# A change to a kernel

A Trainium2 kernel in raw Bass. Each change is traced through the code before it is run; then its result is given, and at the end why.

## The inputs

From the reference program:

~~~python
kernel_name = 'mk_gps_d1_gnn_r8_096f5d'
~~~

The reference program's inputs, by name, type and shape:

~~~text
x: float32 [1250, 512]
src: int32 [40000]
dst: int32 [40000]
L0_gnn_gate_W: float32 [512, 4]
L0_gnn_gate_b: float32 [4]
L0_gnn_Wl: float32 [4, 2, 512, 512]
L0_gnn_bl: float32 [4, 2, 512]
L0_gnn_Wr: float32 [4, 2, 512, 512]
L0_mix_ln1_g: float32 [2, 512]
L0_mix_ln1_b: float32 [2, 512]
L0_mix_ln2_g: float32 [2, 512]
L0_mix_ln2_b: float32 [2, 512]
L0_mix_Wq: float32 [2, 512, 512]
L0_mix_bq: float32 [2, 512]
L0_mix_Wk: float32 [2, 512, 512]
L0_mix_bk: float32 [2, 512]
L0_mix_Wv: float32 [2, 512, 512]
L0_mix_bv: float32 [2, 512]
L0_mix_Wo: float32 [2, 512, 512]
L0_mix_bo: float32 [2, 512]
L0_mix_proj: float32 [2, 256, 64]
L0_mix_W1: float32 [2, 512, 2048]
L0_mix_b1: float32 [2, 2048]
L0_mix_W2: float32 [2, 2048, 512]
L0_mix_b2: float32 [2, 512]
~~~

## The kernel

This version passes the check below. Parts that the changes do not touch are left out, as marked.

~~~python
from contextlib import ExitStack
import numpy as np
import concourse.bass as bass
from concourse import mybir
F32 = mybir.dt.float32
F32R = mybir.dt.float32r
F16 = mybir.dt.float16
BF16 = mybir.dt.bfloat16
I32 = mybir.dt.int32
ACT = mybir.ActivationFunctionType
ALU = mybir.AluOpType
X = mybir.AxisListType.X
MAX_REDUCE = bass.bass_isa.ReduceOp.max
N, D, E = 1250, 512, 40000
T = 10
P = N // T
K = D // 128
CHUNKS = ((0, 500), (500, 500), (1000, 250))
GROUPS3 = ((0, 4), (4, 8), (8, 10))
CE = 125
NC = E // CE
CQ, CR = 4, NC // 4
# ... lines 23 to 26 left out
GW = DG * T
# ... lines 28 to 32 left out
EXPERTS = 4
DEPTH, HEADS, DH, M = 2, 8, 64, 256
PAIRS = HEADS // 2
FF = 2048
FT = FF // 128
NORM = float(DH) ** -0.25
# ... lines 39 to 44 stand in the diff
class OnChip:
    pass
def tile(t):
    return slice(t * P, (t + 1) * P)
def emit_norm_stats(nc, vec, act_done, std_ready, seen, src, st, mv, rstd, std):
    for t in range(T):
        last = nc.vector.bn_stats(st[:, t, :], src[:, t, :])
    vec.drain()
    for t in range(T):
        last = nc.vector.bn_aggr(mv[:, t, :], st[:, t, :])
    last.then_inc(std_ready, 1)
    vec.wait_ge(act_done, seen)
    nc.vector.reciprocal(rstd[:], std[:])
    vec.drain()
def stage_normalise_and_index(nc, m, x, src, dst, xn_dram):
    with ExitStack() as ctx:
        def sb(name, shape, dt=F32):
            return ctx.enter_context(nc.sbuf_tensor(name, shape, dt))
        def sem(name):
            return ctx.enter_context(nc.semaphore(name))
        x_in = nc.alloc_sbuf_tensor_at("x_in", [P, T, D], F32, offset=m.at_parts)
        st = sb("st0", [P, T, 6])
        mv = sb("mv0", [P, T, 2])
        std = sb("std0", [P, T])
        rstd = sb("rstd0", [P, T])
        edge_i = sb("edge_i", [CR, 2, CQ, CE], I32)
        edge_f = sb("edge_f", [CR, 2, CQ, CE])
        src_tile = sb("src_tile", [CR, CQ, CE])
        src_row = sb("src_row", [CR, CQ, CE])
        key = sb("key", [CR, CQ, CE])
# ... lines 75 to 90 left out
        x_loaded = [sem("x_loaded0"), sem("x_loaded1")]
        edges_loaded = sem("edges_loaded")
        consts_made = sem("consts_made")
        ident_cleared = sem("ident_cleared")
        var_ready = sem("var_ready")
        std_made = sem("std_made")
        xn_ready = sem("xn_ready")
        xn_turned = sem("xn_turned")
        xnT_copied = sem("xnT_copied")
        keys_ready = sem("keys_ready")
        keys_turned = sem("keys_turned")
# ... lines 102 to 104 left out
        xv = x.rearrange("(t p) d -> p t d", p=P)
        H = T // 2
# ... lines 107 to 116 stand in the diff
            @block.gpsimd
            def _(pool):
                pool.memset(m.ident[:], 0.0).then_inc(ident_cleared, 1)
# ... lines 120 to 124 left out
                pool.iota(step_i[:], pattern=[[0, CQ], [-B, CR // B]], base=-B, channel_multiplier=1).then_inc(consts_made, 1)
# ... lines 126 to 129 left out
                pool.partition_all_reduce(ends_all[:], ends[:], CR, MAX_REDUCE).then_inc(ends_global, 1)
            @block.scalar
            def _(act):
                act.wait_ge(consts_made, 7)
                act.wait_ge(var_ready, 1)
                nc.scalar.activation(std[:], mv[:, :, 1], ACT.Sqrt, bias=m.eps_col[0:P, :]).then_inc(std_made, 1)
                for t in range(T):
                    act.wait_ge(xn_turned, t + 1)
                    nc.scalar.activation(m.xnT[:, :, tile(t)],
                                         m.ps[:, t % 4, 0:D // 128 * P].rearrange("p (k n) -> p k n", k=K),
                                         ACT.Copy).then_inc(xnT_copied, 1)
# ... lines 141 to 152 stand in the diff
                nc.vector.tensor_scalar(src_tile[:], edge_f[:, 0], float(P), None, ALU.is_ge)
                for k in range(2, T):
                    vec.drain()
                    nc.vector.scalar_tensor_tensor(src_tile[:], edge_f[:, 0], float(k * P), src_tile[:], ALU.is_ge, ALU.add)
                vec.drain()
                nc.vector.scalar_tensor_tensor(src_row[:], src_tile[:], -float(P), edge_f[:, 0], ALU.mult, ALU.add)
                nc.vector.scalar_tensor_tensor(key[:], edge_f[:, 1], float(T), src_tile[:], ALU.mult, ALU.add)\
                    .then_inc(keys_ready, 1)
# ... lines 161 to 181 left out
                for n in range(2):
                    nc.vector.tensor_reduce(ends[:, n, :], cand[:, n].rearrange("p q g -> p g q"), X, ALU.max)\
                        .then_inc(ends_local, 1) if n else \
# ... lines 185 to 190 stand in the diff
                nc.vector.tensor_scalar(rng[:, 0], rng[:, 0], float(NB - 1), None, ALU.min)
                vec.drain()
                nc.vector.tensor_tensor(rng[:, 1], ends_all[0:1, 1], rng[:, 0], ALU.subtract)
# ... lines 194 to 210 left out
                vec.wait_ge(keys_turned, 1)
                nc.vector.tensor_copy(m.src_rowT[:], m.ps[0:CE, 4, 0:NC])
                nc.vector.tensor_copy(m.keyT[:], m.ps[0:CE, 5, 0:NC])
# ... lines 214 to 219 stand in the diff
                        pe.wait_ge(xnT_copied, t - 3)
                    for k in range(K):
# ... lines 222 to 232 stand in the diff
        def sb(name, shape, dt):
            return ctx.enter_context(nc.sbuf_tensor(name, shape, dt))
        def sem(name):
            return ctx.enter_context(nc.semaphore(name))
# ... lines 237 to 253 left out
        with nc.Block() as block:
# ... lines 255 to 283 left out
            def _(pe):
                pe.sem_inc(slots_free, SLOTS)
                pe.wait_ge(zeroed, 1)
                with pe.Fori(0, NG // BANKS) as turn:
                    for bank in range(BANKS):
                        g = turn * BANKS + bank
                        acc = m.ps[0:P, bank, 0:GW]
# ... lines 291 to 305 left out
            def _(act):
                act.sem_inc(banks_free, BANKS)
                with act.Fori(0, NC // R // 2) as pair:
                    for half in range(2):
# ... lines 310 to 313 left out
                        nc.scalar.activation(row_hot[:, bass.ds(r * R, R), :], off_squared[:, half], ACT.Relu,
                                             bias=m.ones[0:CE, 0:1], scale=-1.0).then_inc(rows_ready, 1)
                with act.Fori(0, NG // BANKS) as turn:
                    for bank in range(BANKS):
                        g = turn * BANKS + bank
                        act.wait_ge(group_counted, g + 1)
                        act.wait_ge(group_counted, 1)
# ... lines 321 to 327 stand in the diff
        def sem(name):
            return ctx.enter_context(nc.semaphore(name))
        gw = sb("gw", [128, K, EXPERTS])
        gb = sb("gb", [P, EXPERTS])
        lg = sb("lg", [P, T, EXPERTS])
        top = sb("top", [P, T])
        total = sb("total", [P, T])
        gates = sb("gates", [P, EXPERTS, T])
        rank = sb("rank", [P, EXPERTS, T])
# ... lines 337 to 347 stand in the diff
        gate_exp = sem("gate_exp")
# ... lines 349 to 352 left out
        mean_high = sem("mean_high")
# ... lines 354 to 380 stand in the diff
                            for t in range(T):
                                last = nc.tensor.matmul(m.ps[0:P, 3, t:t + 1], deg_part[:, tile(t)], m.ones[0:P, 0:1],
                                                        start=True, stop=True)
                            last.then_inc(deg_summed, 1)
                        if n >= RING:
                            pe.wait_ge(mean_ready, n - RING + 1)
# ... lines 387 to 392 left out
            def _(act):
# ... lines 394 to 397 left out
                for n, (f, (c0, cn)) in enumerate(SUMS):
                    act.wait_ge(mean_ready, n + 1)
                    nc.scalar.activation(m.parts[:, MEAN, 0, f, c0:c0 + cn], mean[:, n % 2, 0:cn], ACT.Copy).then_inc(mean_high, 1)
            @block.gpsimd
            def _(pool):
# ... lines 403 to 405 left out
                for n, (f, (c0, cn)) in enumerate(SUMS):
                    pool.wait_ge(mean_high, n + 1)
                    pool.tensor_tensor(m.parts[:, MEAN, 1, f, c0:c0 + cn], mean[:, n % 2, 0:cn],
                                       m.parts[:, MEAN, 0, f, c0:c0 + cn].bitcast(F32), ALU.subtract).then_inc(mean_low, 1)
            @block.vector
            def _(vec):
                nc.vector.tensor_reduce(deg_part[:], m.adjT[:, :, 0:N].rearrange("p s d -> p d s"), X, ALU.add)\
# ... lines 413 to 419 stand in the diff
                vec.drain()
                nc.vector.tensor_tensor(lg[:], lg[:], top[:].unsqueeze(2).to_broadcast([P, T, EXPERTS]), ALU.subtract)\
# ... lines 422 to 435 stand in the diff
                for i, (d0, dn) in enumerate(CHUNKS):
                    nc.vector.tensor_reduce(top_chunk[:, i:i + 1], m.ps[0:1, i, 0:dn], X, ALU.max)
# ... lines 438 to 441 left out
                for n, (f, (c0, cn)) in enumerate(SUMS):
# ... lines 443 to 445 left out
                    nc.vector.tensor_tensor(mean[:, n % 2, 0:cn], m.ps[:, 4 + n % RING, 0:cn], inv_row[:, c0:c0 + cn],
                                            ALU.mult).then_inc(mean_ready, 1)
# ... lines 448 to 455 left out
                for e in range(EXPERTS):
# ... lines 457 to 464 left out
                    nc.vector.scalar_tensor_tensor(m.gate[:, e, :], rank[:, e, :], 1.5, gates[:, e, :], ALU.is_lt, ALU.mult)
def emit_split_product(nc, out, lhs, rhs, first, last):
    lhs_high, lhs_low = lhs
    rhs_high, rhs_low = rhs
# ... lines 469 to 477 stand in the diff
    ORDER = (("first", 0), ("first", 1), ("second", 0), ("first", 2), ("second", 1), ("second", 2))
    with ExitStack() as ctx:
        def sb(name, shape, dt=F32):
            return ctx.enter_context(nc.sbuf_tensor(name, shape, dt))
        def sem(name):
            return ctx.enter_context(nc.semaphore(name))
# ... lines 484 to 486 left out
        bl1 = sb("bl1", [128, EXPERTS * K])
        bl2 = sb("bl2", [P, D])
        BLOCK_BYTES, G_BYTES = K * D * 4, T * D * 4
        at_h = -(-nc.sbuf_base // 64) * 64
# ... lines 491 to 496 stand in the diff
        hT = place("hT", [128, 2, 2, K, CHUNKS[0][1]], F32R, at_h)
        w2 = place("w2", [128, 2, 2, K, D], F32R, at_g)
        w1 = place("w1", [128, 2, 2, K, D], F32R, at_w1)
        landing = place("w_landing", [128, LAND, K, D], F32, at_land)
        adj = place("adj", [P, T, N], F32R, m.at_parts)
        at_acc = m.at_parts + -(-T * N * 4 // 64) * 64
        acc = place("acc", [P, T, D], F32, at_acc)
        g_in = place("g_in", [P, G_RING, D], F32, at_acc + G_BYTES)
        assert at_acc + G_BYTES + G_RING * D * 4 <= m.at_parts + 4 * K * N * 4
# ... lines 506 to 520 stand in the diff
            sem("g_high"), sem("g_low"), sem("out_summed"), sem("out_read"), sem("out_added"), sem("gnn_stored"))
        TILES = [range(*c) for c in GROUPS3]
        with nc.Block() as block:
            @block.sync
            def _(sp):
                def load_block(n):
                    W, layer = (Wl, Wr)[n % 2], n // 2 % 2
                    if n >= LAND:
                        sp.wait_ge(w_split, n - LAND + 1)
                    sp.dma_start(landing[:, n % LAND], W[n // 4, layer].rearrange("(k p) n -> p k n", p=128)).then_inc(landed[n % LAND], 16)
                def store(e, c):
                    for t in TILES[c]:
                        sp.wait_ge(g_staged, e * T + t + 1 + 2)
                        sp.dma_start(g_dram[e, t], staged[:, t % 2, 0]).then_inc(g_stored[t % 2], 16)
                        sp.wait_ge(u_staged, e * T + t + 1 + 2)
                        sp.dma_start(u_dram[e, t], staged[:, t % 2, 1]).then_inc(u_stored[t % 2], 16)
                def load_g(e, t):
                    n = e * T + t
                    if n >= G_RING:
                        sp.wait_ge(g_low, n - G_RING + 1)
                    sp.dma_start(g_in[:, n % G_RING], g_dram[e, t]).then_inc(g_loaded[n % G_RING], 16)
                def load_u(e, t):
                    n = e * T + t
# ... lines 544 to 551 stand in the diff
                load_block(3)
                for e in range(EXPERTS):
                    if e:
                        sp.wait_ge(bl2_used, e)
                    sp.dma_start(bl2[:], bl[e, 1].partition_broadcast(P)).then_inc(bl2_loaded, 16)
# ... lines 557 to 560 left out
                    if e == LAST:
                        sp.wait_ge(h_summed, EXPERTS * HN)
                        sp.dma_start(adj[:].bitcast(F32), adj_dram).then_inc(adj_loaded, 16)
                        for n in range(2):
# ... lines 565 to 571 stand in the diff
                    store(e, 2)
# ... lines 573 to 581 stand in the diff
                            load_g(e + 1, t)
                sp.wait_ge(out_added, EXPERTS * T)
                sp.dma_start(gnn_dram.rearrange("(t p) d -> p t d", p=P), acc[:]).then_inc(gnn_stored, 16)
# ... lines 585 to 646 left out
            def _(act):
                def weight_high(block_n, e):
                    n = block_n % 2
                    act.wait_ge(landed[n], e * 32 + 16 * (block_n // 2 + 1))
                    dst = (w1, w2)[block_n // 2 % 2]
                    nc.scalar.activation(dst[:, n, 0], landing[:, n], ACT.Copy).then_inc(w_high, 1)
                def hidden(e, c):
                    c0, cn = CHUNKS[c]
                    for f in range(K):
                        n = c * K + f
                        act.wait_ge(h_summed, e * HN + (n + 1))
# ... lines 658 to 661 left out
                def stage_g(e, c):
                    for t in TILES[c]:
# ... lines 664 to 669 stand in the diff
                    for layer, c in ORDER:
                        if layer == "first":
# ... lines 672 to 677 stand in the diff
                    act.wait_ge(u_summed, e * T + T)
# ... lines 679 to 682 left out
                weight_high(1, 0)
# ... lines 684 to 696 stand in the diff
                    n = block_n % 2
                    pool.wait_ge(w_high, e * 4 + (block_n + 1))
                    dst = (w1, w2)[block_n // 2 % 2]
                    pool.tensor_tensor(dst[:, n, 1], landing[:, n], dst[:, n, 0].bitcast(F32), ALU.subtract).then_inc(w_split, 1)
                def expert(e, last):
                    weight_low(2, e)
                    weight_low(3, e)
                    for c, (c0, cn) in enumerate(CHUNKS):
                        for f in range(K):
                            n = c * K + f
                            pool.wait_ge(h_high, e * HN + (n + 1))
                            pool.tensor_tensor(hT[:, c % 2, 1, f, 0:cn], tmp[:, n % 2, 0:cn], hT[:, c % 2, 0, f, 0:cn].bitcast(F32),
                                               ALU.subtract).then_inc(h_low, 1)
# ... lines 710 to 725 left out
            def _(vec):
# ... lines 727 to 731 left out
                with vec.Fori(0, EXPERTS) as e:
                    for layer, c in ORDER:
# ... lines 734 to 739 left out
                        else:
                            if c == 0:
                                vec.wait_ge(bl2_loaded, e * 16 + 16)
                            for t in TILES[c]:
                                vec.wait_ge(u_summed, e * T + (t + 1))
                                vec.wait_ge(u_stored[t % 2], e * (16 * T // 2) + 16 * (t // 2 + 1))
                                nc.vector.tensor_tensor(staged[:, t % 2, 1], m.ps[0:P, 4 + t % 2 * 2 + 1, :], bl2[:], ALU.add)\
# ... lines 747 to 754 stand in the diff
                        vec.wait_ge(out_summed, n + 1)
                        vec.wait_ge(u_loaded[n % U_RING], 16 * (n // U_RING + 1))
                        nc.vector.scalar_tensor_tensor(o[:, t % 2, :], m.ps[0:P, t % 2, :], m.inv_col[:, t:t + 1], u_in[:, n % U_RING],
                                                       ALU.mult, ALU.add).then_inc(out_read, 1)
                        vec.drain()
# ... lines 760 to 766 stand in the diff
    W1 = [4 + 2 * b for b in range(QUARTERS)]
    W2 = [5 + 2 * b for b in range(QUARTERS)]
    SLOT = [0, 1, 0, 1] + [0, 1, 2, 3] * (QUARTERS // 2)
    VW = DH + 1
    OUT_TILES = 512 // (2 * VW)
    CW = 6 * K + FT
    xm = m.xm
    with ExitStack() as ctx:
        def sb(name, shape, dt=F32):
            return ctx.enter_context(nc.sbuf_tensor(name, shape, dt))
        def sem(name):
            return ctx.enter_context(nc.semaphore(name))
# ... lines 779 to 792 left out
        st = sb("st1", [P, T, 6])
        mv = sb("mv1", [P, T, 2])
        std = sb("std1", [P, T])
        rstd = sb("rstd1", [P, T])
# ... lines 797 to 804 left out
        eps_feature = sb("eps_feature", [128, 1])
# ... lines 806 to 818 stand in the diff
        kp = place("kp", [P, 2, T, D], F32, at_kp)
        landing = place("landing", [128, K, D], F32, at_kp + 2 * SLOT_BYTES)
        v = place("v", [P, T, HEADS, VW], F32, at_v)
        o = place("o", [P, T, D], F32, at_o)
        z = o
# ... lines 824 to 830 stand in the diff
        var_ready, std_made, z_ready, y_turned = sem("var_ready1"), sem("std_made1"), sem("z_ready"), sem("y_turned")
# ... lines 832 to 841 left out
        wo_summed, wo_added, h_summed, ff_summed, ff_added = (
# ... lines 843 to 847 left out
        HQ = K * len(CHUNKS)
# ... lines 849 to 856 left out
        assert sorted(t for tiles in FEATURES_AT for t in tiles) == list(range(T)) and len(FEATURES_AT) == T + 2
        OUT_GROUPS = [(t, min(t + OUT_TILES, T)) for t in range(0, T, OUT_TILES)]
        NOG = PAIRS * len(OUT_GROUPS)
# ... lines 860 to 866 stand in the diff
                for i in range(DEPTH):
                    blocks = [w[a][i] for a in ("Wq", "Wk", "Wv", "Wo")]
                    for b in range(QUARTERS):
                        blocks += [w["W1"][i, :, b * D:(b + 1) * D], w["W2"][i, b * D:(b + 1) * D, :]]
                    for n, a in enumerate(blocks):
# ... lines 872 to 875 left out
                        sp.dma_start(landing[:], a.rearrange("(k p) n -> p k n", p=128)).then_inc(w_landed, 16)
                        if n == WQ:
# ... lines 878 to 880 left out
                            for c in range(2):
                                sp.dma_start(proj[:, :, c, :], pv).then_inc(proj_loaded, 16)
                            if i:
# ... lines 884 to 889 stand in the diff
                    return slots[SLOT[n]]
                def turn_rows(i, half):
                    for n, (k, (t0, t1)) in enumerate(TURNS):
# ... lines 893 to 1139 left out
            def _(vec):
# ... lines 1141 to 1145 left out
                    last = nc.vector.memset(halves[h * DH:(h + 1) * DH, h:h + 1], 0.5)
                last.then_inc(halves_ready, 1)
# ... lines 1148 to 1154 stand in the diff
                        nc.vector.bn_stats(st[:, t, :], xm[:, t, :])
                    vec.drain()
                    for t in range(t0, t1):
                        last = nc.vector.bn_aggr(mv[:, t, :], st[:, t, :])
                    last.then_inc(var_ready, 1)
                    vec.wait_ge(std_made, i * 6 + (half * 3 + g + 1))
                    nc.vector.reciprocal(rstd[:, t0:t1], std[:, t0:t1])
                    vec.drain()
                    for t in range(t0, t1):
                        nc.vector.tensor_scalar(z[:, t, :], xm[:, t, :], mv[:, t, 0:1], rstd[:, t:t + 1],
                                                ALU.subtract, ALU.mult).then_inc(z_ready, 1)
# ... lines 1166 to 1168 left out
                with vec.Fori(0, DEPTH) as i:
# ... lines 1170 to 1194 left out
                    for b in ATTENTION:
                        jk, jf = keys_of(b), features_of(b)
                        for s in range(T + 2):
# ... lines 1198 to 1216 left out
                            if b >= 0 and 0 <= t < T and (t % OUT_TILES == OUT_TILES - 1 or t == T - 1):
# ... lines 1218 to 1220 left out
                                ov = m.ps[0:P, 4 + group % 2, 0:n * 2 * VW].rearrange("p (t h c) -> p t h c", h=2, c=VW)
# ... lines 1222 to 1246 left out
                    for b in range(QUARTERS):
# ... lines 1248 to 1250 left out
                        for t in range(T):
                            vec.wait_ge(ff_summed, i * FT_ALL + (b * T + t + 1))
                            nc.vector.tensor_tensor(xm[:, t, :], xm[:, t, :], m.ps[0:P, t % 2, :], ALU.add).then_inc(ff_added, 1)
                        vec.drain()
            @block.gpsimd
            def _(pool):
                def weight_low(i, n):
                    pool.wait_ge(w_high, i * BLOCKS + n + 1)
                    pool.tensor_tensor(slots[SLOT[n]][:, 1], landing[:], slots[SLOT[n]][:, 0].bitcast(F32), ALU.subtract).then_inc(w_split, 1)
# ... lines 1260 to 1266 stand in the diff
                        split_low(i, n, yT[:, 1, k, t0 * P:t1 * P], yT[:, 0, k, t0 * P:t1 * P], (t1 - t0) * P)
                    weight_low(i, WK)
                    pool.wait_ge(rows_loaded, i * 48 + 48)
                    for t in range(T):
                        pool.tensor_tensor(xm[:, t, :], xm[:, t, :], rows[:, 1, :], ALU.add).then_inc(bo_added, 1)
# ... lines 1272 to 1286 left out
                    for t in range(T):
                        pool.tensor_tensor(xm[:, t, :], xm[:, t, :], rows[:, 2, :], ALU.add).then_inc(b2_added, 1)
                    for b in range(QUARTERS):
                        for c, (c0, cn) in enumerate(CHUNKS):
                            for f in range(K):
                                split_low(i, 2 * G + b * HQ + c * K + f, hT[:, 1, f, c0:c0 + cn], hT[:, 0, f, c0:c0 + cn], cn)
                            if c == 0:
# ... lines 1294 to 1309 stand in the diff
        rstd = sb("rstd2", [P, T])
        count_i = sb("count_i", [P, 2, DIGITS], I32)
        down = sb("down", [P, DIGITS])
        up = sb("up", [P, DIGITS])
# ... lines 1314 to 1324 left out
        result_i = sb("result_i", [P, T], I32)
        nibble_i = sb("nibble_i", [P, 2, T], I32)
# ... lines 1327 to 1351 stand in the diff
                nc.scalar.activation(std[:], mv[:, :, 1], ACT.Sqrt, bias=m.eps_col[0:P, :]).then_inc(std_made, 1)
            @block.vector
            def _(vec):
                v = nc.vector
# ... lines 1356 to 1372 stand in the diff
                for n, c in enumerate((MARK, SHL, SHR)):
                    v.tensor_scalar(flag[:, n, :], ln[:, :, c], 0.5, None, ALU.is_gt)
# ... lines 1375 to 1417 left out
                for a in range(2):
                    v.tensor_tensor(hot[:, :, a, :], hot[:, :, a, :], amp[:].unsqueeze(2).to_broadcast([P, T, DIGITS]), ALU.mult)
                vec.drain()
# ... lines 1421 to 1428 stand in the diff
    g_dram = nc.dram_tensor("g_dram", [EXPERTS, T, P, D], F32, kind="Internal").ap()
    u_dram = nc.dram_tensor("u_dram", [EXPERTS, T, P, D], F32, kind="Internal").ap()
    gnn_dram = nc.dram_tensor("gnn_dram", [N, D], F32, kind="Internal").ap()
    with ExitStack() as ctx:
        ctx.enter_context(nc.allow_non_contiguous_dma(reason="bias vectors, one feature per partition"))
        def sb(name, shape, dt=F32):
            return ctx.enter_context(nc.sbuf_tensor(name, shape, dt))
        m = OnChip()
        m.ps = ctx.enter_context(nc.psum_tensor("ps", [128, 8, 512], F32))
        m.ident = sb("ident", [128, 128])
        m.ones = sb("ones", [128, 128])
        m.eps_col = sb("eps_col", [128, 1])
# ... lines 1441 to 1446 stand in the diff
            m.at_parts = -(-nc.sbuf_base // 32) * 32
            m.parts = gsb("parts", [128, 2, 2, K, N], F32R)
            with ExitStack() as counting:
                def csb(name, shape, dt=F32):
                    return counting.enter_context(nc.sbuf_tensor(name, shape, dt))
                m.adjT = csb("adjT", [P, T, N])
                m.xnT = csb("xnT", [128, K, N])
                m.xn = csb("xn", [P, T, D])
                m.src_rowT = csb("src_rowT", [CE, NC])
                m.keyT = csb("keyT", [CE, NC])
                m.shift = csb("shift", [P, NG])
                m.hot = csb("hot", [P, GW], F16)
# ... lines 1459 to 1470 stand in the diff
def kernel(**inputs):
# ... lines 1472 to 1483 left out
~~~

## The check

Each version is built for the chip and then run in the instruction-level simulator with its race detector on. The run must end, and the outputs must be finite and agree with the reference within bounds. A version can fail by a data race, a semaphore race, a deadlock, NaN or inf, wrong values, a read of memory that it has not written, or a refusal by the build. The simulator fills memory that was never written with NaN and refuses most reads of bytes that still belong to an earlier tile. The race detector takes semaphore waits and drains, with what follows from them, as order. Queue order serves between TensorE's matmuls and transposes, except in the row-tile case below; on another engine it does not order a compute instruction's write after an earlier compute instruction's read, whatever the distance. It also counts as data races, when nothing orders them, two engines on one PSUM bank and 32-partition quadrant, reads included; two matmuls from different row tiles of one tiling mode into one bank and quadrant; and two Pool instructions in which different Q7 cores both read or both write the same 16 partitions, the cores being counted from each operand's start partition. A wait on an engine's compute instruction covers its earlier compute instructions. Most reads of SBUF or PSUM bytes last written under another tensor's name are refused, padding included.

## Change 1, to the kernel above

~~~diff
--- before.py
+++ after.py
@@ -39,6 +39,7 @@
 FEATURE_EPS = 1e-4
 LN_EPS = 1e-5
 XN, MEAN = 0, 1
+LAND = 2
 EXACT_COUNTS = 1 << 12
 FC, FCN = 5, 250
 FCT = FCN // P
@@ -107,10 +108,10 @@
         with nc.Block() as block:
             @block.sync
             def _(sp):
+                for n, a in enumerate((src, dst)):
+                    sp.dma_start(edge_i[:, n], a.rearrange("(q r e) -> r q e", q=CQ, e=CE)).then_inc(edges_loaded, 16)
                 for h in range(2):
                     sp.dma_start(x_in[:, h * H:(h + 1) * H, :], xv[:, h * H:(h + 1) * H, :]).then_inc(x_loaded[h], 16)
-                for n, a in enumerate((src, dst)):
-                    sp.dma_start(edge_i[:, n], a.rearrange("(q r e) -> r q e", q=CQ, e=CE)).then_inc(edges_loaded, 16)
                 sp.wait_ge(xn_ready, T)
                 sp.dma_start(xn_dram.rearrange("(t p) d -> p t d", p=P), m.xn[:]).then_inc(xn_stored, 16)
                 sp.wait_ge(xn_stored, 16)
@@ -141,12 +142,6 @@
             @block.vector
             def _(vec):
                 vec.wait_ge(consts_made, 7)
-                for h in range(2):
-                    vec.wait_ge(x_loaded[h], 16)
-                emit_norm_stats(nc, vec, std_made, var_ready, 1, x_in, st, mv, rstd, std)
-                for t in range(T):
-                    nc.vector.tensor_scalar(m.xn[:, t, :], x_in[:, t, :], mv[:, t, 0:1], rstd[:, t:t + 1],
-                                            ALU.subtract, ALU.mult).then_inc(xn_ready, 1)
                 vec.wait_ge(edges_loaded, 32)
                 nc.vector.tensor_copy(edge_f[:], edge_i[:])
                 vec.drain()
@@ -185,6 +180,12 @@
                         nc.vector.tensor_reduce(ends[:, n, :], cand[:, n].rearrange("p q g -> p g q"), X, ALU.max)
                 nc.vector.tensor_copy(m.shift[:], shift_i[:])
                 nc.vector.tensor_copy(m.hot[:], hot_i[:])
+                for h in range(2):
+                    vec.wait_ge(x_loaded[h], 16)
+                emit_norm_stats(nc, vec, std_made, var_ready, 1, x_in, st, mv, rstd, std)
+                for t in range(T):
+                    nc.vector.tensor_scalar(m.xn[:, t, :], x_in[:, t, :], mv[:, t, 0:1], rstd[:, t:t + 1],
+                                            ALU.subtract, ALU.mult).then_inc(xn_ready, 1)
                 vec.wait_ge(ends_global, 1)
                 nc.vector.tensor_scalar(rng[:, 0], ends_all[0:1, 0], -1.0, float(NB), ALU.mult, ALU.add)
                 vec.drain()
@@ -214,6 +215,11 @@
             @block.tensor
             def _(pe):
                 pe.wait_ge(consts_made, 7)
+                pe.wait_ge(keys_ready, 1)
+                for n, a in enumerate((src_row, key)):
+                    for q in range(CQ):
+                        last = nc.tensor.transpose(m.ps[0:CE, 4 + n, q * CR:(q + 1) * CR], a[:, q, :], m.ident[0:CR, 0:CR])
+                last.then_inc(keys_turned, 1)
                 for t in range(T):
                     pe.wait_ge(xn_ready, t + 1)
                     if t >= 4:
@@ -222,11 +228,6 @@
                         last = nc.tensor.transpose(m.ps[:, t % 4, k * P:(k + 1) * P], m.xn[:, t, k * 128:(k + 1) * 128],
                                                    m.ident[0:P, 0:P])
                     last.then_inc(xn_turned, 1)
-                pe.wait_ge(keys_ready, 1)
-                for n, a in enumerate((src_row, key)):
-                    for q in range(CQ):
-                        last = nc.tensor.transpose(m.ps[0:CE, 4 + n, q * CR:(q + 1) * CR], a[:, q, :], m.ident[0:CR, 0:CR])
-                last.then_inc(keys_turned, 1)
 def stage_count_edges(nc, m):
     LO, STEPS = (1 << LO_BITS) - 1, (1 << STEPS_BITS) - 1
     with ExitStack() as ctx:
@@ -321,7 +322,7 @@
                         nc.scalar.activation(m.adjT[:, :, bass.ds(g * DG, DG)],
                                              m.ps[0:P, bank, 0:GW].rearrange("p (d s) -> p s d", s=T),
                                              ACT.Copy).then_inc(banks_free, 1)
-def stage_gates_and_first_sum(nc, m, gate_W, gate_b, adj_dram):
+def stage_gates_and_first_sum(nc, m, gate_W, gate_b, adj_dram, Wl, Wr):
     with ExitStack() as ctx:
         def sb(name, shape, dt=F32):
             return ctx.enter_context(nc.sbuf_tensor(name, shape, dt))
@@ -337,11 +338,12 @@
         beats = sb("beats", [P, EXPERTS, T])
         deg_part = sb("deg_part", [P, N])
         inv_row = sb("inv_row", [128, N])
-        inv_tmp = sb("inv_tmp", [128, N])
         inv_ctmp = sb("inv_ctmp", [P, T])
         mean = sb("mean", [128, 2, CHUNKS[0][1]])
+        landing = nc.alloc_sbuf_tensor_at("first_landing", [128, LAND, K, D], F32, offset=m.at_landing)
         top_chunk = sb("top_chunk", [1, len(CHUNKS)])
         top_all = sb("top_all", [1, 1])
+        assert nc.sbuf_base <= m.at_landing
         gate_loaded = sem("gate_loaded")
         gate_summed = sem("gate_summed")
         gate_shifted = sem("gate_shifted")
@@ -354,27 +356,30 @@
         mean_low = sem("mean_low")
         xn_high = sem("xn_high")
         adj_stored = sem("adj_stored")
+        GATES_AT = 64
         SUMS = [(f, chunk) for f in range(K) for chunk in CHUNKS]
-        RING = 3
+        RING = 4
         with nc.Block() as block:
             @block.sync
             def _(sp):
                 sp.dma_start(gw[:], gate_W.rearrange("(k p) e -> p k e", p=128)).then_inc(gate_loaded, 16)
                 sp.dma_start(gb[:], gate_b.partition_broadcast(P)).then_inc(gate_loaded, 16)
                 sp.dma_start(adj_dram, m.adjT[:]).then_inc(adj_stored, 16)
+                for n, W in enumerate((Wl, Wr)):
+                    sp.dma_start(landing[:, n], W[0, 0].rearrange("(k p) n -> p k n", p=128)).then_inc(m.landed[n], 16)
                 sp.wait_ge(adj_stored, 16)
             @block.tensor
             def _(pe):
                 pe.wait_ge(gate_loaded, 32)
                 for t in range(T):
                     for k in range(K):
-                        last = nc.tensor.matmul(m.ps[0:P, 7, t * EXPERTS:(t + 1) * EXPERTS], m.xnT[:, k, tile(t)], gw[:, k, :],
+                        last = nc.tensor.matmul(m.ps[0:P, 3, GATES_AT + t * EXPERTS:GATES_AT + (t + 1) * EXPERTS], m.xnT[:, k, tile(t)], gw[:, k, :],
                                                 start=(k == 0), stop=(k == K - 1))
                 last.then_inc(gate_summed, 1)
                 n = 0
                 for f in range(K):
                     for c0, cn in CHUNKS:
-                        if n == 3:
+                        if n == RING:
                             pe.wait_ge(deg_part_ready, 1)
                             for i, (d0, dn) in enumerate(CHUNKS):
                                 nc.tensor.matmul(m.ps[:, i, 0:dn], m.ones[0:P, :], deg_part[:, d0:d0 + dn], start=True, stop=True)
@@ -413,7 +418,7 @@
                     .then_inc(deg_part_ready, 1)
                 vec.wait_ge(gate_loaded, 32)
                 vec.wait_ge(gate_summed, 1)
-                nc.vector.tensor_tensor(lg[:], m.ps[0:P, 7, 0:T * EXPERTS].rearrange("p (t e) -> p t e", e=EXPERTS),
+                nc.vector.tensor_tensor(lg[:], m.ps[0:P, 3, GATES_AT:GATES_AT + T * EXPERTS].rearrange("p (t e) -> p t e", e=EXPERTS),
                                         gb[:].unsqueeze(1).to_broadcast([P, T, EXPERTS]), ALU.add)
                 vec.drain()
                 nc.vector.tensor_reduce(top[:], lg[:], X, ALU.max)
@@ -422,14 +427,14 @@
                     .then_inc(gate_shifted, 1)
                 vec.wait_ge(deg_summed, 1)
                 for i, (d0, dn) in enumerate(CHUNKS):
-                    nc.vector.tensor_scalar(inv_tmp[:, d0:d0 + dn], m.ps[:, i, 0:dn], 1.0, None, ALU.max)
+                    nc.vector.tensor_scalar(inv_row[:, d0:d0 + dn], m.ps[:, i, 0:dn], 1.0, None, ALU.max)
                 nc.vector.tensor_scalar(inv_ctmp[:], m.ps[0:P, 3, 0:T], 1.0, None, ALU.max)
                 vec.drain()
-                nc.vector.reciprocal(inv_tmp[:], inv_tmp[:])
+                nc.vector.reciprocal(inv_row[:], inv_row[:])
                 nc.vector.reciprocal(inv_ctmp[:], inv_ctmp[:])
                 vec.drain()
                 for i, (d0, dn) in enumerate(CHUNKS):
-                    nc.vector.scalar_tensor_tensor(inv_row[:, d0:d0 + dn], m.ps[:, i, 0:dn], 0.0, inv_tmp[:, d0:d0 + dn],
+                    nc.vector.scalar_tensor_tensor(inv_row[:, d0:d0 + dn], m.ps[:, i, 0:dn], 0.0, inv_row[:, d0:d0 + dn],
                                                    ALU.is_gt, ALU.mult)
                 nc.vector.scalar_tensor_tensor(m.inv_col[:], m.ps[0:P, 3, 0:T], 0.0, inv_ctmp[:], ALU.is_gt, ALU.mult)
                 vec.drain()
@@ -469,9 +474,8 @@
     nc.tensor.matmul(out, lhs_high, rhs_high, start=first, stop=False)
     nc.tensor.matmul(out, lhs_high, rhs_low, start=False, stop=False)
     return nc.tensor.matmul(out, lhs_low, rhs_high, start=False, stop=last)
-def stage_experts(nc, m, Wl, bl, Wr, adj_dram, g_dram, u_dram, gnn_dram):
-    LAND = 2
-    G_RING = U_RING = 4
+def stage_experts(nc, m, x, Wl, bl, Wr, xn_dram, adj_dram, g_dram, u_dram, gnn_dram):
+    G_RING, U_RING = 4, 3
     NC3 = len(CHUNKS)
     HN = K * NC3
     LAST = EXPERTS - 1
@@ -491,6 +495,10 @@
         at_g = at_h + 2 * 2 * K * CHUNKS[0][1] * 4
         at_w1 = at_g + 4 * BLOCK_BYTES
         at_land = at_w1 + 4 * BLOCK_BYTES
+        assert at_land <= m.at_landing
+        at_land = m.at_landing
+        at_w1 = at_land - 4 * BLOCK_BYTES
+        at_g = at_w1 - 4 * BLOCK_BYTES
         assert at_g + 4 * G_BYTES <= at_land + LAND * BLOCK_BYTES and 2 * G_BYTES >= 4 * BLOCK_BYTES
         def place(name, shape, dt, offset):
             return nc.alloc_sbuf_tensor_at(name, shape, dt, offset=offset)
@@ -506,15 +514,18 @@
         g = [place(f"g{n}", [P, 2, T, D], F32R, at_g + (1 - n) * 2 * G_BYTES) for n in range(2)]
         u_in = place("u_in", [P, U_RING, D], F32, at_h)
         o = place("o_gnn", [P, 2, D], F32, at_h + U_RING * D * 4)
+        m.at_xm = at_h + (U_RING + 2) * D * 4
+        m.xm = place("xm", [P, T, D], F32, m.at_xm)
+        assert m.at_xm + T * D * 4 <= at_g
         bl1_loaded, bl1_turned, bl1_ready, bl2_loaded, bl2_used = (
             sem("bl1_loaded"), sem("bl1_turned"), sem("bl1_ready"), sem("bl2_loaded"), sem("bl2_used"))
-        landed = [sem("landed0"), sem("landed1")]
+        landed = m.landed
         w_high, w_split = sem("e_high"), sem("e_split")
         h_summed, h_exact, h_high, h_low = sem("h_summed"), sem("h_exact_ready"), sem("h_high"), sem("h_low")
         g_summed, g_staged, u_summed, u_staged = sem("g_summed"), sem("g_staged"), sem("u_summed"), sem("u_staged")
         g_stored = [sem("g_stored0"), sem("g_stored1")]
         u_stored = [sem("u_stored0"), sem("u_stored1")]
-        adj_loaded = sem("adj_loaded")
+        adj_loaded, x_loaded = sem("adj_loaded"), sem("x_loaded")
         g_loaded = [sem(f"g_loaded{n}") for n in range(G_RING)]
         u_loaded = [sem(f"u_loaded{n}") for n in range(U_RING)]
         g_high, g_low, out_summed, out_read, out_added, gnn_stored = (
@@ -544,8 +555,6 @@
                     if n >= U_RING:
                         sp.wait_ge(out_added, n - U_RING + 1)
                     sp.dma_start(u_in[:, n % U_RING], u_dram[e, t]).then_inc(u_loaded[n % U_RING], 16)
-                load_block(0)
-                load_block(1)
                 for e in range(EXPERTS):
                     sp.dma_start(bl1_rows[e * K:(e + 1) * K, :], bl[e, 0].rearrange("(k p) -> k p", p=128)).then_inc(bl1_loaded, 16)
                 load_block(2)
@@ -565,7 +574,11 @@
                             sp.wait_ge(g_stored[n], 16 * (T // 2) + 16)
                         for t in range(G_RING):
                             load_g(0, t)
+                        sp.dma_start(acc[:], x.rearrange("(t p) d -> p t d", p=P)).then_inc(x_loaded, 16)
                     store(e, 1)
+                    if e == LAST:
+                        for t in range(G_RING, T):
+                            load_g(0, t)
                     if e < LAST:
                         load_block(4 * e + 6)
                         load_block(4 * e + 7)
@@ -573,9 +586,9 @@
                 for n in range(2):
                     sp.wait_ge(g_stored[n], 16 * (EXPERTS * T // 2) + 16)
                     sp.wait_ge(u_stored[n], 16 * (EXPERTS * T // 2) + 16)
-                for t in range(G_RING, T):
-                    load_g(0, t)
                 for e in range(EXPERTS):
+                    if e == 1:
+                        sp.dma_start(m.xm[:], xn_dram.rearrange("(t p) d -> p t d", p=P)).then_inc(m.xm_loaded, 16)
                     for t in range(T):
                         load_u(e, t)
                         if e < LAST:
@@ -664,6 +677,10 @@
                         act.wait_ge(g_summed, e * T + (t + 1))
                         act.wait_ge(g_stored[t % 2], e * (16 * T // 2) + 16 * (t // 2 + 1))
                         nc.scalar.activation(staged[:, t % 2, 0], m.ps[0:P, 4 + t % 2 * 2, :], ACT.Copy).then_inc(g_staged, 1)
+                def split_g(e, t):
+                    n = e * T + t
+                    act.wait_ge(g_loaded[n % G_RING], 16 * (n // G_RING + 1))
+                    nc.scalar.activation(g[e % 2][:, 0, t, :], g_in[:, n % G_RING], ACT.Copy).then_inc(g_high, 1)
                 def expert(e, last):
                     weight_high(2, e)
                     weight_high(3, e)
@@ -672,6 +689,9 @@
                             hidden(e, c)
                         else:
                             stage_g(e, c)
+                            if last and c == 1:
+                                for t in range(T):
+                                    split_g(0, t)
                         if (layer, c) == ("first", 2) and not last:
                             weight_high(4, e)
                             weight_high(5, e)
@@ -684,13 +704,11 @@
                 with act.Fori(0, LAST) as e:
                     expert(e, False)
                 expert(LAST, True)
-                for e in range(EXPERTS):
+                for e in range(1, EXPERTS):
                     if e >= 2:
                         act.wait_ge(out_summed, (e - 1) * T)
                     for t in range(T):
-                        n = e * T + t
-                        act.wait_ge(g_loaded[n % G_RING], 16 * (n // G_RING + 1))
-                        nc.scalar.activation(g[e % 2][:, 0, t, :], g_in[:, n % G_RING], ACT.Copy).then_inc(g_high, 1)
+                        split_g(e, t)
             @block.gpsimd
             def _(pool):
                 def weight_low(block_n, e):
@@ -747,8 +765,7 @@
                                     .then_inc(u_staged, 1)
                     vec.drain().then_inc(bl2_used, 1)
                 vec.sem_inc(out_read, 2)
-                nc.vector.memset(acc[:], 0.0)
-                vec.drain()
+                vec.wait_ge(x_loaded, 16)
                 for e in range(EXPERTS):
                     for t in range(T):
                         n = e * T + t
@@ -760,7 +777,7 @@
                         nc.vector.tensor_scalar(o[:, t % 2, :], o[:, t % 2, :], 0.0, m.gate[:, e, t:t + 1], ALU.max, ALU.mult)
                         vec.drain()
                         nc.vector.tensor_tensor(acc[:, t, :], acc[:, t, :], o[:, t % 2, :], ALU.add).then_inc(out_added, 1)
-def stage_mixer(nc, m, w, xn_dram):
+def stage_mixer(nc, m, w, gnn_dram):
     WQ, WK, WV, WO = range(4)
     QUARTERS = FF // D
     BLOCKS = 4 + 2 * QUARTERS
@@ -806,13 +823,15 @@
         SLOT_BYTES, KP_BYTES, V_BYTES = 2 * K * D * 4, T * D * 4, T * HEADS * VW * 4
         at_y = -(-nc.sbuf_base // 64) * 64
         at_qk = at_y + 2 * K * N * 4
-        at_kp = at_qk + 2 * K * N * 4
-        at_v = at_kp + 2 * KP_BYTES
+        at_v = m.at_xm + T * D * 4
         at_o = at_v + V_BYTES
+        at_kp = at_o + KP_BYTES
+        assert at_qk + 2 * K * N * 4 <= m.at_xm and at_kp + 2 * KP_BYTES <= nc.sbuf_top
         assert 2 * SLOT_BYTES + K * D * 4 <= 2 * KP_BYTES and 2 * SLOT_BYTES <= V_BYTES + KP_BYTES and SLOT_BYTES <= V_BYTES
         def place(name, shape, dt, offset):
             return nc.alloc_sbuf_tensor_at(name, shape, dt, offset=offset)
         yT = place("yT", [128, 2, K, N], F32R, at_y)
+        m.gnn = place("gnn", [P, T, D], F32, at_y)
         qT = place("qT", [128, K, N], F32, at_qk)
         kT = place("kT", [128, K, N], F32, at_qk + K * N * 4)
         hT = place("hidT", [128, 2, K, N], F32R, at_qk)
@@ -824,7 +843,7 @@
         squares = [place(f"squares{n}", [128, N], F32, at_o + n * (T * D * 4 // PAIRS // 32 * 32)) for n in range(PAIRS)]
         assert T * D * 4 // PAIRS // 32 * 32 >= N * 4
         slots = [place(f"wslot{n}", [128, 2, K, D], F32R, (at_kp if n < 2 else at_v) + n % 2 * SLOT_BYTES) for n in range(4)]
-        x_loaded, cols_loaded, rows_loaded, proj_loaded = sem("xm_loaded"), sem("cols_loaded"), sem("rows_loaded"), sem("proj_loaded")
+        cols_loaded, rows_loaded, proj_loaded = sem("cols_loaded"), sem("rows_loaded"), sem("proj_loaded")
         w_landed, w_high, w_split = sem("w_landed"), sem("w_high"), sem("w_split")
         cols_turned, layer_cols_ready = sem("cols_turned"), sem("layer_cols_ready")
         proj_turned, projT_ready, halves_ready = sem("proj_turned"), sem("projT_ready"), sem("halves_ready")
@@ -860,7 +879,6 @@
         with nc.Block() as block:
             @block.sync
             def _(sp):
-                sp.dma_start(xm[:], xn_dram.rearrange("(t p) d -> p t d", p=P)).then_inc(x_loaded, 16)
                 for n, a in enumerate(("ln1_g", "ln1_b", "ln2_g", "ln2_b", "bq", "bk")):
                     sp.dma_start(col_rows[n * DEPTH * K:(n + 1) * DEPTH * K, :], w[a].rearrange("l (k p) -> (l k) p", p=128)).then_inc(cols_loaded, 16)
                 sp.dma_start(col_rows[6 * DEPTH * K:, :], w["b1"].rearrange("l (f p) -> (l f) p", p=128)).then_inc(cols_loaded, 16)
@@ -884,6 +902,8 @@
                                 sp.wait_ge(b2_added, i * T)
                             for j, r in enumerate(("bv", "bo", "b2")):
                                 sp.dma_start(rows[:, j], w[r][i].partition_broadcast(P)).then_inc(rows_loaded, 16)
+                sp.wait_ge(h_summed, DEPTH * QUARTERS * HQ)
+                sp.dma_start(m.gnn[:], gnn_dram.rearrange("(t p) d -> p t d", p=P)).then_inc(m.gnn_loaded, 16)
             @block.tensor
             def _(pe):
                 def parts(n):
@@ -1148,7 +1168,7 @@
                 vec.wait_ge(cols_turned, 1)
                 nc.vector.tensor_copy(all_cols[:], m.ps[:, 6, 0:DEPTH * CW])
                 vec.drain()
-                vec.wait_ge(x_loaded, 16)
+                vec.wait_ge(m.xm_loaded, 16)
                 def norm_group(i, half, g):
                     t0, t1 = GROUPS3[g]
                     for t in range(t0, t1):
@@ -1260,7 +1280,7 @@
                 def split_low(i, n, dst, high, width):
                     pool.wait_ge(high_ready, i * SPLITS + n + 1)
                     pool.tensor_tensor(dst, tmp[:, n % 2, 0:width], high.bitcast(F32), ALU.subtract).then_inc(low_ready, 1)
-                pool.wait_ge(x_loaded, 16)
+                pool.wait_ge(m.xm_loaded, 16)
                 for i in range(DEPTH):
                     weight_low(i, WQ)
                     for n, (k, (t0, t1)) in enumerate(TURNS):
@@ -1294,16 +1314,16 @@
                                 weight_low(i, W2[b])
                             if c == 2 and b + 1 < QUARTERS:
                                 weight_low(i, W1[b + 1])
-def stage_shift_unit(nc, m, x, gnn_dram, out):
+def stage_shift_unit(nc, m, out):
     MARK, SHL, SHR, LO, DIGITS, OUT = 0, 39, 40, 64, 16, 128
+    WIDE = OUT + 2 * DIGITS
     with ExitStack() as ctx:
         def sb(name, shape, dt=F32):
             return ctx.enter_context(nc.sbuf_tensor(name, shape, dt))
         def sem(name):
             return ctx.enter_context(nc.semaphore(name))
-        y = sb("y", [P, T, D])
-        gnn = sb("gnn", [P, T, D])
-        ln = sb("ln", [P, T, D])
+        y = m.xm
+        ln = nc.alloc_sbuf_tensor_at("ln", [P, T, D], F32, offset=m.at_xm + T * D * 4)
         st = sb("st2", [P, T, 6])
         mv = sb("mv2", [P, T, 2])
         std = sb("std2", [P, T])
@@ -1327,25 +1347,27 @@
         nibble = sb("nibble", [P, 2, T])
         amp = sb("amp", [P, T])
         hot = sb("hot2", [P, T, 2, DIGITS])
-        x_loaded, gnn_loaded = sem("y_loaded"), sem("gnn_loaded")
         counts_made, var_ready, std_made = sem("counts_made"), sem("var_ready2"), sem("std_made2")
-        out_ready, out_stored = sem("out_ready"), sem("out_stored")
-        xv = x.rearrange("(t p) d -> p t d", p=P)
+        ln_ready, wide_ready, narrow_ready, out_stored = (
+            sem("ln_ready"), sem("wide_ready"), sem("narrow_ready"), sem("out_stored"))
         ov = out.rearrange("(t p) d -> p t d", p=P)
         with nc.Block() as block:
             @block.sync
             def _(sp):
-                sp.dma_start(y[:], xv).then_inc(x_loaded, 16)
-                sp.dma_start(gnn[:], gnn_dram.rearrange("(t p) d -> p t d", p=P)).then_inc(gnn_loaded, 16)
                 for h in range(2):
                     a, b = h * T // 2, (h + 1) * T // 2
-                    sp.wait_ge(out_ready, b)
-                    sp.dma_start(ov[:, a:b, :], ln[:, a:b, :]).then_inc(out_stored, 16)
-                sp.wait_ge(out_stored, 32)
+                    sp.wait_ge(wide_ready, b)
+                    sp.dma_start(ov[:, a:b, WIDE:], ln[:, a:b, WIDE:]).then_inc(out_stored, 16)
+                sp.wait_ge(narrow_ready, 1)
+                sp.dma_start(ov[:, :, 0:WIDE], ln[:, :, 0:WIDE]).then_inc(out_stored, 16)
+                sp.wait_ge(out_stored, 48)
             @block.gpsimd
             def _(pool):
                 pool.iota(count_i[:, 0], pattern=[[-1, DIGITS]], base=DIGITS, channel_multiplier=0).then_inc(counts_made, 1)
                 pool.iota(count_i[:, 1], pattern=[[1, DIGITS]], base=0, channel_multiplier=0).then_inc(counts_made, 1)
+                for t in range(T):
+                    pool.wait_ge(ln_ready, t + 1)
+                    pool.tensor_tensor(ln[:, t, WIDE:], ln[:, t, WIDE:], y[:, t, WIDE:], ALU.add).then_inc(wide_ready, 1)
             @block.scalar
             def _(act):
                 act.wait_ge(var_ready, 1)
@@ -1356,17 +1378,13 @@
                 vec.wait_ge(counts_made, 2)
                 v.tensor_copy(down[:], count_i[:, 0])
                 v.tensor_copy(up[:], count_i[:, 1])
-                vec.wait_ge(x_loaded, 16)
-                vec.wait_ge(gnn_loaded, 16)
+                vec.wait_ge(m.gnn_loaded, 16)
                 for t in range(T):
-                    v.tensor_tensor(y[:, t, :], y[:, t, :], gnn[:, t, :], ALU.add)
-                vec.drain()
-                for t in range(T):
-                    v.tensor_tensor(y[:, t, :], y[:, t, :], m.xm[:, t, :], ALU.add)
+                    v.tensor_tensor(y[:, t, :], y[:, t, :], m.gnn[:, t, :], ALU.add)
                 vec.drain()
                 emit_norm_stats(nc, vec, std_made, var_ready, 1, y, st, mv, rstd, std)
                 for t in range(T):
-                    v.tensor_scalar(ln[:, t, :], y[:, t, :], mv[:, t, 0:1], rstd[:, t:t + 1], ALU.subtract, ALU.mult)
+                    v.tensor_scalar(ln[:, t, :], y[:, t, :], mv[:, t, 0:1], rstd[:, t:t + 1], ALU.subtract, ALU.mult).then_inc(ln_ready, 1)
                 vec.drain()
                 v.scalar_tensor_tensor(first[:].rearrange("p t a d -> p t (a d)"), ln[:, :, LO:LO + 3 * DIGITS], 0.5,
                                        ln[:, :, LO:LO + 3 * DIGITS], ALU.is_gt, ALU.bypass)
@@ -1421,8 +1439,7 @@
                 v.tensor_tensor(ln[:, :, OUT:OUT + 2 * DIGITS], ln[:, :, OUT:OUT + 2 * DIGITS],
                                 hot[:].rearrange("p t a d -> p t (a d)"), ALU.add)
                 vec.drain()
-                for t in range(T):
-                    v.tensor_tensor(ln[:, t, :], ln[:, t, :], y[:, t, :], ALU.add).then_inc(out_ready, 1)
+                v.tensor_tensor(ln[:, :, 0:WIDE], ln[:, :, 0:WIDE], y[:, :, 0:WIDE], ALU.add).then_inc(narrow_ready, 1)
 def gps_block(nc, a, out):
     xn_dram = nc.dram_tensor("xn_dram", [N, D], F32, kind="Internal").ap()
     adj_dram = nc.dram_tensor("adj_dram", [P, T, N], F32, kind="Internal").ap()
@@ -1441,6 +1458,10 @@
         m.inv_col = sb("inv_col", [P, T])
         m.gate = sb("gate", [P, EXPERTS, T])
         m.top_degree = sb("top_degree", [1, 1], I32)
+        m.landed = [ctx.enter_context(nc.semaphore(f"landed{n}")) for n in range(LAND)]
+        m.gnn_loaded = ctx.enter_context(nc.semaphore("gnn_loaded"))
+        m.xm_loaded = ctx.enter_context(nc.semaphore("xm_loaded"))
+        m.at_landing = nc.sbuf_top // 32 * 32 - LAND * K * D * 4
         with ExitStack() as graph:
             def gsb(name, shape, dt=F32):
                 return graph.enter_context(nc.sbuf_tensor(name, shape, dt))
@@ -1459,12 +1480,11 @@
                 m.ranges = csb("ranges", [1, NG], I32)
                 stage_normalise_and_index(nc, m, a["x"], a["src"], a["dst"], xn_dram)
                 stage_count_edges(nc, m)
-                stage_gates_and_first_sum(nc, m, a["L0_gnn_gate_W"], a["L0_gnn_gate_b"], adj_dram)
+                stage_gates_and_first_sum(nc, m, a["L0_gnn_gate_W"], a["L0_gnn_gate_b"], adj_dram, a["L0_gnn_Wl"], a["L0_gnn_Wr"])
             nc.disable_value_cache = True
-            stage_experts(nc, m, a["L0_gnn_Wl"], a["L0_gnn_bl"], a["L0_gnn_Wr"], adj_dram, g_dram, u_dram, gnn_dram)
-        m.xm = sb("xm", [P, T, D])
-        stage_mixer(nc, m, {k[len("L0_mix_"):]: v for k, v in a.items() if k.startswith("L0_mix_")}, xn_dram)
-        stage_shift_unit(nc, m, a["x"], gnn_dram, out)
+            stage_experts(nc, m, a["x"], a["L0_gnn_Wl"], a["L0_gnn_bl"], a["L0_gnn_Wr"], xn_dram, adj_dram, g_dram, u_dram, gnn_dram)
+        stage_mixer(nc, m, {k[len("L0_mix_"):]: v for k, v in a.items() if k.startswith("L0_mix_")}, gnn_dram)
+        stage_shift_unit(nc, m, out)
 _INS = ["x", "src", "dst", "L0_gnn_gate_W", "L0_gnn_gate_b", "L0_gnn_Wl", "L0_gnn_bl", "L0_gnn_Wr", "L0_mix_ln1_g", "L0_mix_ln1_b",
         "L0_mix_ln2_g", "L0_mix_ln2_b", "L0_mix_Wq", "L0_mix_bq", "L0_mix_Wk", "L0_mix_bk", "L0_mix_Wv", "L0_mix_bv",
         "L0_mix_Wo", "L0_mix_bo", "L0_mix_proj", "L0_mix_W1", "L0_mix_b1", "L0_mix_W2", "L0_mix_b2"]
~~~

### Trace

1. Hunks in order.
- `LAND` becomes global.
- Stage 0: the edge DMAs and key work move before the x normalisation on sync, vector and PE.
- Gates: `inv_tmp` goes away. `first_landing` is placed at `m.at_landing` and two DMAs raise `m.landed[n]`. Gate logits move from bank 7 to bank 3, columns 64 to 103. `RING` goes from 3 to 4, so sums use banks 4 to 7. `inv_row` is computed in place.
- Experts: `at_land`, `at_w1` and `at_g` are anchored at the top, and `U_RING` is 3. `m.xm` is placed and loaded there, `load_block(0)` and `load_block(1)` are removed, and g splitting of expert 0 starts early. `acc` is loaded with x instead of zeros.
- Mixer: new addresses, `m.gnn` at `at_y`, and `m.xm_loaded` replaces `x_loaded`.
- Shift unit: `y = m.xm`, `ln` placed after it, Pool adds columns 160 to 511, vector adds 0 to 159, and three stores are issued.

2. Stage 0: can the new order deadlock? Vector waits `edges_loaded` 32, computes keys and raises `keys_ready`. PE waits only `consts_made` and `keys_ready`, writes banks 4 and 5, then waits `xn_ready` t+1. Vector produces `xn_ready` before it waits `keys_turned`. ACT waits `var_ready`, which vector raises before its `act_done` wait. For t = 0, 4 and 9, PE waits `xnT_copied` 1 at t=4 and 6 at t=9, both supplied by ACT. There is no cycle. `x_in` is still read only after both `x_loaded` waits.

3. Gates, `inv_row` in place: `tensor_scalar` writes it, a drain follows, then `reciprocal` in place, a drain, then `scalar_tensor_tensor` reads and writes the same elements. The printed drains order these.

4. Gates, PSUM banks. PE issues ten gate groups into `m.ps[0:P, 3, GATES_AT + t*4 : ...]`: t=0 columns 64 to 67, t=5 84 to 87, t=9 100 to 103. Each group runs start to stop before the next, so clearing the bank's bits for the next group costs no finished sum. `last.then_inc(gate_summed, 1)` follows.
Sums n = 0, 1, 2, 3 go to banks 4, 5, 6, 7. At n=4 PE executes `pe.wait_ge(deg_part_ready, 1)`, writes banks 0, 1, 2, then ten matmuls into `m.ps[0:P, 3, t:t + 1]`, then raises `deg_summed`. The logits now share bank 3 with those ten.

5. Are the degree columns disjoint from the logits? Columns 0 to 9 against 64 to 103: yes, the bytes do not overlap. The check counts bank and quadrant, however. The Trainium skill's PSUM page states that a TensorE write against a VectorE read in one bank and 32-partition quadrant collides even on disjoint columns. Both accesses cover partitions 0 to 124, hence all four quadrants.

6. What orders vector's logit read before PE's degree writes? Vector's sequence is `tensor_reduce(deg_part...)` with `.then_inc(deg_part_ready, 1)`, then `wait_ge(gate_loaded, 32)`, `wait_ge(gate_summed, 1)`, then `tensor_tensor(lg[:], m.ps[0:P, 3, GATES_AT:...])`.
The increment PE waits on belongs to the reduce, which stands before the logit read. A wait on it covers the reduce and earlier instructions, not the later read. `gate_summed` orders the read after the gate matmuls only.
The first increment after the read is `gate_shifted`, and the printed PE block from the `n == RING` test to `last.then_inc(deg_summed, 1)` has no wait on it. The `mean_ready` wait comes only after the degree matmuls, and for n below 4 it is not executed at all.
In the old code the logits stood in bank 7 while the sums used 4 to 6, so the missing edge did no harm.

7. Could an unseen line close this? The body of one sum (lines 387 to 392) is left out and could hold a wait. The signals after `lg` visible by name are `gate_shifted` and `gate_exp`, and a sum of neighbour features has no need of them. On the printed lines vector read and PE write of bank 3 are unordered. The later read of `m.ps[0:P, 3, 0:T]` is ordered by `deg_summed`.

8. Landing across stages. Gates writes 16384 bytes as tensor `first_landing`, with `landed` 16 each. Experts declares `place("w_landing", ..., at_land)` with `at_land = m.at_landing`, and sync no longer loads blocks 0 and 1.
ACT's `weight_high(1, 0)` waits `landed[1]` for 16, satisfied by the earlier DMA, then reads `landing[:, 1]` under the name `w_landing`. Those bytes were last written under `first_landing`. The check refuses such a read, so this is a second fault, met a stage later.

9. Experts, early g split. `G_BYTES` is 20480, `BLOCK_BYTES` 8192. `g[0]` spans at_g+40960 to at_g+81920, over w1 (at_g+32768 to 65536) and landing (65536 to 81920). ACT writes it after `stage_g(LAST, 1)`, which waits `g_summed` of tile 7; PE had by then done ("first", 2), the last use of w1. The landing's last splits fed w2, already used. Sync loads t = 4 to 9 after `store(e, 1)`, whose `g_staged` and `u_staged` waits do not depend on those splits. The Pool low half is left out.

10. `m.xm` spans at_h+10240 to at_h+30720, above `u_in` (6144) and `o` (4096), over old `hT`. Its DMA is issued after the final `u_stored` waits, hence after the products that read `hT`. `x_loaded` 16 precedes the first `acc` add, and `acc` lies in parts, whose readers ended at `h_summed` EXPERTS*HN.

11. Shift unit: `m.gnn` is loaded and read under one name. Pool's `ln` columns 160 and up are disjoint from vector's digit columns 64 to 159; `ln_ready` orders them. `y` is only read there. Three stores give 48, matching `wait_ge(out_stored, 48)`.

12. Weighing. Two faults stand: the unordered bank 3 pair in the gates stage, and the landing read under a second name in the experts stage. The race is independent of timing for a detector that takes order from semaphores, and it lies in the earlier stage. Forecast: a data race on PSUM bank 3 between PE's degree matmuls and vector's logit read, with the refused read as the next candidate.

Verdict before the run: it fails with a data race (chance of passing: 4 in 100).

### Result

The version failed with a data race.

~~~text
PsumBankConflict: PSUM bank conflict (core 0): PE WRITE(ps) and the earlier DVE READ(ps) both use PSUM bank 3, partitions 0-31, and nothing orders them: the earlier instruction is DVE instruction #555 and engine PE is only synchronized with DVE instructions through #554.
Prior Instruction I-1478 : DVE TensorTensor wait:S[gate_summed]>=1 out=[dt.float32@lg_set:[[40, 125], [1, 40]]] in=[dt.float32@ps_set+1600:[[4096, 125], [1, 40]], dt.float32@gb_set:[[4, 125], [0, 10], [1, 4]]] op=AluOpType.add 
Current Instruction I-1309 :  PE Matmult out=[dt.float32@ps_set+1536:[[4096, 125], [1, 1]]] in=[dt.float32@ones_set:[[128, 125], [1, 1]], dt.float32@deg_part_set:[[1250, 125], [1, 125]]] start_tensor_calc=True stop_tensor_calc=True tile_size=(128, 128) tile_position=(0, 0) 
~~~

## Trying a fix

Step 6 found it: PE's I-1309 (`ps_set+1536`, bank 3) is synchronized through DVE #554, while #555, I-1478, reads logits at `ps_set+1600`. PE needs a wait on `gate_shifted`, raised after that read. Step 8's two-name landing is mended too, by sharing one tensor.

~~~diff
--- before.py
+++ after.py
@@ -341,5 +341,5 @@
         inv_ctmp = sb("inv_ctmp", [P, T])
         mean = sb("mean", [128, 2, CHUNKS[0][1]])
-        landing = nc.alloc_sbuf_tensor_at("first_landing", [128, LAND, K, D], F32, offset=m.at_landing)
+        landing = m.landing = nc.alloc_sbuf_tensor_at("first_landing", [128, LAND, K, D], F32, offset=m.at_landing)
         top_chunk = sb("top_chunk", [1, len(CHUNKS)])
         top_all = sb("top_all", [1, 1])
@@ -382,4 +382,5 @@
                         if n == RING:
                             pe.wait_ge(deg_part_ready, 1)
+                            pe.wait_ge(gate_shifted, 1)
                             for i, (d0, dn) in enumerate(CHUNKS):
                                 nc.tensor.matmul(m.ps[:, i, 0:dn], m.ones[0:P, :], deg_part[:, d0:d0 + dn], start=True, stop=True)
@@ -506,5 +507,5 @@
         w2 = place("w2", [128, 2, 2, K, D], F32R, at_g)
         w1 = place("w1", [128, 2, 2, K, D], F32R, at_w1)
-        landing = place("w_landing", [128, LAND, K, D], F32, at_land)
+        landing = m.landing
         adj = place("adj", [P, T, N], F32R, m.at_parts)
         at_acc = m.at_parts + -(-T * N * 4 // 64) * 64
~~~

`gate_shifted` reaches 1 after the logit read and needs only `gate_summed`, which PE raises earlier, so the wait closes the pair without a cycle. The landing keeps its address and 16384 bytes, now under one name across both stages. The remaining risk is a later fault hidden by this stop, above all in the moved addresses of the mixer and shift stages or in left-out Pool lines. Chance of passing: 77 in 100.

The patched version passed the check.

The pass confirms that the two changes, the wait in one hunk and the shared tensor in two, together suffice in the simulator; neither was tested alone, and the patched version was not run on a chip. The wait cures the race. It gives up the overlap of PE's degree matmuls with the reduce and subtract behind the read. An increment on the `lg` read itself would bind less. The forecast's "needs only `gate_summed`" is false: Vector also waits `vec.wait_ge(gate_loaded, 32)`, harmlessly, as PE waits it too.

## Why change 1 failed

The deciding rule, from the check and the PSUM page, goes by bank and 32-partition quadrant, so disjoint columns do not help. Before the change the logits stood in bank 7, away from both the degree columns in bank 3 and the sums in banks 4 to 6.

The chip is exposed too. The PSUM page measured `PSUM_COLLISION`, mostly with wrong read data, when a TensorE write and a VectorE read overlap in one bank and quadrant. Whether they overlap here depends on timing, which was not run: on how PE's first four sums and its three matmuls into banks 0 to 2 fall against Vector's degree reduce and logit read.

The trace in hindsight. The forecast was right, by the real cause. Step 6 decided it, and step 5 gave the bank rule. Recounted values hold, among them columns 64 to 103, `G_BYTES` 20480 and the `xm` span 10240 to 30720. One sentence is false as written: step 11 says that `y` is only read in the shift unit, yet Vector first writes it with `v.tensor_tensor(y[:, t, :], y[:, t, :], m.gnn[:, t, :], ALU.add)`. It is only read from the statistics on, after a drain, so Pool's reads behind `ln_ready` are still ordered and the conclusion stands.

Step 7 left open whether lines 387 to 392 hold a wait. The message settles that nothing there orders the pair. Step 7's list of signals after the read is incomplete: it leaves out `mean_ready`. Vector raises that only after its wait on `deg_summed`, so it cannot order the pair, and the conclusion stands.

Step 8 named a second fault, the landing read under another name. The failing run stopped before it, and no run had the wait without the shared tensor, so the refusal was never seen. The patched version does not have the two names, since both stages use one tensor. Step 9 left the Pool low half open, and the passing run found nothing there.

To carry over. When a result is moved into a PSUM bank that another engine's writes later reuse, check that the read is ordered before those writes wherever the two share a 32-partition quadrant, even where the columns are disjoint. The order can come from the writer's wait on an increment that the reader's engine raises on the read or on a later compute instruction, or from a chain of waits that starts with such an increment. A signal raised before the read does not cover it.
